# A change to a kernel

A Trainium2 kernel in raw Bass. Each change is traced through the code before it is run; then its result is given, and at the end why.

## The inputs

From the reference program:

~~~python
kernel_name = 'mk_flamingo_gated_d4_seqx_r8_5f686c'
~~~

The reference program's inputs, by name, type and shape:

~~~text
x: float32 [8, 128, 512]
ctx_4096: float32 [8, 128, 512]
mask_BxSxS2_bk0: bool [8, 128, 128]
g_xattn: float32 [4]
g_ffn: float32 [4]
L0_xattn_position_bias: float32 [32, 128, 128]
L0_xattn_ln_weight: float32 [512]
L0_xattn_w_q: float32 [4096, 512]
L0_xattn_w_k: float32 [4096, 512]
L0_xattn_w_v: float32 [4096, 512]
L0_xattn_w_out: float32 [512, 4096]
L0_ffn_W_base: float32 [512, 512]
L0_ffn_b_base: float32 [512]
L0_ffn_W_router: float32 [8, 512]
L0_ffn_A_stack: float32 [8, 16, 512]
L0_ffn_B_stack: float32 [8, 512, 16]
L1_xattn_Wq: float32 [1536, 512]
L1_xattn_Wk: float32 [384, 512]
L1_xattn_Wv: float32 [384, 512]
L1_xattn_Wo: float32 [512, 1536]
L1_ffn_W_base: float32 [512, 512]
L1_ffn_b_base: float32 [512]
L1_ffn_W_gate: float32 [8, 512]
L1_ffn_A: float32 [8, 16, 512]
L1_ffn_B: float32 [8, 512, 16]
L2_xattn_Wq: float32 [512, 512]
L2_xattn_bq: float32 [512]
L2_xattn_Wk: float32 [512, 512]
L2_xattn_bk: float32 [512]
L2_ffn_weight_q: int32 [512, 512]
L2_ffn_scale: float32 [512, 8]
L2_ffn_zp: float32 [512, 8]
L2_ffn_bias: float32 [512]
L3_xattn_Wq: float32 [512, 512]
L3_xattn_bq: float32 [512]
L3_xattn_Wk: float32 [512, 128]
L3_xattn_bk: float32 [128]
L3_xattn_Wv: float32 [512, 128]
L3_xattn_bv: float32 [128]
L3_xattn_Wo: float32 [512, 512]
L3_xattn_bo: float32 [512]
L3_ffn_w_gate: float32 [256, 512]
L3_ffn_s_wgate: float32 [256]
L3_ffn_w_up: float32 [256, 512]
L3_ffn_s_wup: float32 [256]
L3_ffn_w_down: float32 [512, 256]
L3_ffn_s_wdown: float32 [512]
L3_ffn_inv_gate: float32 [512]
L3_ffn_inv_up: float32 [512]
L3_ffn_inv_inter: float32 [256]
~~~

## The kernel

This version passes the check below. Parts that the changes do not touch are left out, as marked.

~~~python
from contextlib import ExitStack
from collections import namedtuple
import concourse.bass as bass
from concourse import mybir
F32 = mybir.dt.float32
F32R = mybir.dt.float32r
BF16 = mybir.dt.bfloat16
U8 = mybir.dt.uint8
U32 = mybir.dt.uint32
I32 = mybir.dt.int32
ALU = mybir.AluOpType
ACT = mybir.ActivationFunctionType
AX_X = mybir.AxisListType.X
P = 128
NB = 8
D = 512
DC = D // P
NPAIR = NB // 2
PT2 = 2 * P
# ... lines 20 to 25 left out
H1, KV1, HD1 = 16, 4, 96
G1 = H1 // KV1
NCH = 3
BLK = P - HD1
# ... lines 30 to 69 left out
PASSES = ((0, 0), (0, 1), (1, 0))
C_PARTS = [(c, slice(h * HT, (h + 1) * HT)) for c in range(2) for h in range(2)] + [(c, slice(0, NB * P)) for c in (2, 3)]
X_ORDER = [b for k in range(NPAIR) for b in (k, k + NPAIR)]
def build(nc, A, out):
    with ExitStack() as ctx:
        sems = {}
        def S(name):
            if name not in sems:
                sems[name] = ctx.enter_context(nc.semaphore(name))
            return sems[name]
        def sb(stack, name, shape, dt=F32):
            return stack.enter_context(nc.sbuf_tensor(name, shape, dt))
        banks2 = [ctx.enter_context(nc.psum_tensor(f"banks{k}", [P, 2, 512], F32)) for k in range(4)]
        def bank(n):
            return banks2[n // 2][:, n % 2, :]
        x_res = sb(ctx, "x_res", [P, NB, D])
# ... lines 86 to 88 left out
        gates = sb(ctx, "gates", [P, 8])
# ... lines 90 to 170 left out
        q1_lo = sb(ctx_f, "q1_part1", [HD1, 2, G1, PT2], F32R)
# ... lines 172 to 211 left out
        k1_lo[3] = sb(ctx_b, "k1_part1_3", [HD1, 2, 2 * P], F32R)
# ... lines 213 to 215 left out
        ctx_1 = ExitStack()
        in_place, raw1 = {}, {}
        for n, cols in (("wq1", H1 * HD1), ("wk1", KV1 * HD1), ("wv1", KV1 * HD1)):
            high_1 = sb(ctx_1, n + "_0", [P, DC, cols], F32R)
            ctx_x = ExitStack()
            raw1[n] = sb(ctx_x, n + "_raw", [P, DC, cols])
            ctx_x.close()
# ... lines 223 to 231 stand in the diff
        ctx_1.close()
        ctx_2 = ExitStack()
        wq3 = sb(ctx_2, "wq3", [P, DC, D])
# ... lines 235 to 240 left out
        ctx_g = ExitStack()
# ... lines 242 to 261 left out
        ctx_x = ExitStack()
# ... lines 263 to 273 left out
        kmask = sb(ctx_p, "kmask", [P, 2, KV3 // 2])
        kmask2 = sb(ctx_p, "kmask2", [P, KV3 // 2])
# ... lines 276 to 321 left out
        def _(sp):
# ... lines 323 to 329 left out
            for half in range(2):
                t = slice(half * HT, (half + 1) * HT)
                sp.dma_start(c_raw[:, 0, t], A["ctxT"][:, 0, t]).then_inc(S(f"c0{'ab'[half]}_loaded"), 16)
# ... lines 333 to 338 left out
            for n in range(2):
                for b in (2 * n, NPAIR + 2 * n):
                    sp.dma_start(x_res[:, b:b + 2, :], x_dram[:, b:b + 2, :]).then_inc(S(f"x{n}_loaded"), 16)
            load("q", A["w0q"][0])
            for k, g in enumerate(("g_xattn", "g_ffn")):
                sp.dma_start(gates[:, 4 * k:4 * k + 4], row(A[g])).then_inc(S("g_loaded"), 16)
# ... lines 345 to 383 left out
            def load_ctx(i):
                sp.dma_start(cTp[:], A["ctxT"][:, :, bass.ds(i * PT2, PT2)]).then_inc(S("cT_ld"), 16)
            load_ffn("f0")
            for k in ("f0", "f1", "f2", "x3"):
                sp.dma_start(tb[k][:], row(A["b_" + k])).then_inc(S("tb_ld"), 16)
            load_ctx(0)
            sp.wait_ge(S("res"), NB)
# ... lines 391 to 402 stand in the diff
            next_ctx(NPAIR, 0)
            for m in "kq":
                sp.dma_start(raw2[m][:], A[f"w{m}2"]).then_inc(S("wkq2_ld"), 16)
# ... lines 406 to 436 left out
            with sp.Fori(0, NB) as b:
                sp.wait_ge(S("res"), NB * L3F + b + 1)
                sp.dma_start(out_dram[:, b, :], x_res[:, b, :]).then_inc(S("stored"), 16)
            sp.wait_ge(S("stored"), 16 * NB)
        @block.gpsimd
        def _(pool):
# ... lines 443 to 446 left out
            pool.affine_select(out=ident[:], in_=ident[:], compare_op=ALU.not_equal, fill=1.0, base=0,
                               pattern=[[-1, P]], channel_multiplier=1).then_inc(S("const_ready"), 1)
            def split(slot, n):
                pool.wait_ge(S(f"w{slot}_hi"), n + PARTS_0[slot])
                pool.tensor_tensor(w_part[slot][1][:], w_raw[slot][:], w_part[slot][0][:].bitcast(F32),
                                   ALU.subtract).then_inc(S(f"w{slot}_lo"), 1)
            for c in range(DC):
                t = slice(c * 2 * P, (c + 1) * 2 * P)
                pool.wait_ge(S("wk_hi"), min(c, 2) + 1)
                pool.tensor_tensor(w_part["k"][1][:, t], w_raw["k"][:, t], w_part["k"][0][:, t].bitcast(F32),
                                   ALU.subtract).then_inc(S("wk_lo"), 1)
            def first_values(c):
                v = V_PARTS[c]
                pool.wait_ge(S("wv_hi"), c + 1)
                pool.tensor_tensor(w_part["v"][1][:, v], w_raw["v"][:, v], w_part["v"][0][:, v].bitcast(F32),
                                   ALU.subtract).then_inc(S("wv_lo"), 1)
# ... lines 463 to 483 left out
            def add_bias(L, i, t, js=(0, 1)):
                for j in js:
                    pool.wait_ge(S("res"), NB * L + 2 * i + j - 1)
                    pool.tensor_tensor(xb[:, j, :], x_res[:, 2 * i + j, :], t[:], ALU.add).then_inc(S("xb_ready"), 1)
# ... lines 488 to 497 left out
            def rest(parts, raw, name, n=1, c0=0, c1=DC):
                pool.wait_ge(S(name + "_hi"), n)
                for c in range(c0, c1):
                    e = pool.tensor_tensor(parts[1][:, c, :], raw[:, c, :], parts[0][:, c, :].bitcast(F32), ALU.subtract)
                if c1 == DC:
                    e.then_inc(S(name + "_lo"), 1)
            def context_rest(n):
                rest(cTpp, cTp, "cT", n + 1)
# ... lines 506 to 514 stand in the diff
            def x1_end():
                pool.wait_ge(S("wkv1_lo"), 2)
                queries_rest(1)
                pool.wait_ge(S("ffn_out"), NB)
                context_rest(0)
# ... lines 520 to 527 stand in the diff
            rest(f1p, ffn["f1"]["base"], "wf")
            def x2_end():
                pool.wait_ge(S("xn_ready"), NB * (L1F - 1) + NB + 2)
                rest(wk2, raw2["k"], "wk2")
                context_rest(NPAIR)
            def x2_weights():
                pool.wait_ge(S("xn_ready"), NB * (L1F - 1) + NB)
                rest(wq2, raw2["q"], "wq2")
# ... lines 536 to 538 left out
            def x2_pool(i, last):
                if not last:
                    rsqrt(NPAIR * (L2X - 1) + i + 2)
                if not (isinstance(i, int) and i + 2 >= NPAIR):
                    context_rest(NPAIR + i + 2)
            pairs_split(pool, x2_pool, lambda: rest(w2, zp2, "wf", 2), nothing, nothing)
            rsqrt(NPAIR * (L2F - 1) + 1)
            pool.wait_ge(S("res"), NB * (L2X + 1))
            pool.memset(kmask[:], 1.0)
            pool.memset(vbd[:], 0.0)
            pool.drain()
            pool.affine_select(out=kmask[:], in_=kmask[:], compare_op=ALU.is_ge, fill=0.0, base=0,
                               pattern=[[-HALF3, 2], [-HD3, KV3 // 2]], channel_multiplier=1)
            pool.drain()
# ... lines 553 to 559 stand in the diff
                pool.tensor_tensor(rstd[:, 2:4], ve[:, 2:4], neg_half[:, 2:4], ALU.pow).then_inc(S("f3_rstd"), 1)
            def f3_smooth(n, j, w):
                pool.wait_ge(S("f3_xh"), 2 * n + j + 1)
                pool.tensor_tensor(xs[:, j, w, :], xh[:, j, :], inv3[:, w, :], ALU.mult).then_inc(S("f3_xs"), 1)
            pool.wait_ge(S("f3_ld"), 9 * 16)
            pool.wait_ge(S("tb_ready"), 2)
            def x3_divide(U, h):
                k = slice(4 * h, 4 * h + 4)
                pool.wait_ge(S("x3_rs"), 2 * U + h + 1)
                pool.tensor_tensor(p3[:, U % 3, k], p3[:, U % 3, k], rs[:, U % 3, k].unsqueeze(2).to_broadcast([P, 4, P]),
                                   ALU.mult).then_inc(S(f"x3_p{h}"), 1)
# ... lines 571 to 608 left out
        def _(act):
            def context_chunk(c, t=slice(0, NB * P), part=""):
                act.wait_ge(S(f"c{c}{part}_loaded"), 16)
                act.activation(cT[0][:, c, t], c_raw[:, c, t], ACT.Copy).then_inc(S("c_hi"), 1)
            def round_w(slot, n):
                act.wait_ge(S(f"w{slot}_ld"), 16 * (n + 1))
                act.activation(w_part[slot][0][:], w_raw[slot][:], ACT.Copy).then_inc(S(f"w{slot}_hi"), 1)
            def round_part(slot, t):
                act.activation(w_part[slot][0][:, t], w_raw[slot][:, t], ACT.Copy).then_inc(S(f"w{slot}_hi"), 1)
            def store_half(dst, src, done):
                act.wait_ge(S("pj"), done)
                act.activation(dst, src, ACT.Copy).then_inc(S("pj_out"), 1)
# ... lines 621 to 624 left out
            def round_q(n):
                act.wait_ge(S("q_sum"), n + 1)
                act.activation(w_part["q"][0][:], w_raw["q"][:], ACT.Copy).then_inc(S("wq_hi"), 1)
# ... lines 628 to 644 left out
            def rows_high(k):
                t = slice(k * P, (k + 1) * P)
                if k == NPAIR - 1:
                    act.wait_ge(S("xw_ready"), 3 * k + 2)
                    act.activation(xT[0][:, 0:2, :, t], stage[k][:, 0:2], ACT.Copy).then_inc(S("x_prep"), 1)
                    act.wait_ge(S("xw_ready"), 3 * k + 3)
                    act.activation(xT[0][:, 2:, :, t], stage[k][:, 2:], ACT.Copy).then_inc(S("x_prep"), 1)
                    return
                act.wait_ge(S("xw_ready"), 3 * k + 3)
                act.activation(xT[0][:, :, :, t], stage[k][:], ACT.Copy).then_inc(S("x_prep"), 1)
# ... lines 655 to 659 left out
            act.wait_ge(S("const_ready"), 1)
# ... lines 661 to 673 left out
            act.activation(gates[:], gates[:], ACT.Tanh).then_inc(S("gates_ready"), 1)
# ... lines 675 to 683 left out
            def store_pT(p, g):
                act.wait_ge(S("tp"), 4 * p + g + 1)
                act.activation(pTA[:, g % 2, :], bank(4), ACT.Copy).then_inc(S("pT_ready"), 1)
            def store_at(p, g):
                act.wait_ge(S("pv"), 4 * p + g + 1)
                act.activation(at_at(0, p, g), bank(5), ACT.Copy).then_inc(S("at_hi"), 1)
# ... lines 690 to 734 left out
            def store_xnT(L, i, js=(0, 1), banks=(0, 1)):
                for j in js:
                    act.wait_ge(S("tr"), NB * (L - 1) + 2 * i + j + 1)
                    src, t = bank(banks[j]).rearrange("p (c t) -> p c t", c=DC), slice(j * P, (j + 1) * P)
                    if L in WHOLE:
                        act.activation(xnT[:, :, t], src, ACT.Copy).then_inc(S("xnT_ready"), 1)
                    if L in PARTS:
                        act.activation(xnTp[0][:, :, t], src, ACT.Copy).then_inc(S("xnT_hi"), 1)
            def high(part, raw, name):
                act.activation(part[:], raw, ACT.Copy).then_inc(S(name + "_hi"), 1)
# ... lines 745 to 749 left out
            def ffn_act(L):
                second = int(L == L1F)
                def body(i, last):
# ... lines 753 to 756 left out
                    for j in range(2):
                        act.wait_ge(S("ffn_hst"), NB * second + 2 * i + j + 1)
                        act.activation(hsT[:, j, :], bank(2 + j)[:, 256:256 + P], ACT.Copy).then_inc(S("ffn_hsT"), 1)
                    store_next(L, i, last)
                return body
            def x1_act(i, last):
                for c in range(NCH):
                    act.wait_ge(S("k1_mm"), NCH * i + c + 1)
                    src = bank(2 + c).rearrange("p (s b t) -> p b s t", s=2, b=2)
                    act.activation(k1[:, c].rearrange("p b (s t) -> p b s t", s=2), src[0:HD1], ACT.Copy)
                    act.activation(k1[c * BLK:(c + 1) * BLK, G1 - 1].rearrange("p b (s t) -> p b s t", s=2), src[HD1:P],
                                   ACT.Copy).then_inc(S("k1_ready"), 1)
                def queries(kv, c0, c1):
                    act.wait_ge(S("q1_mm"), 8 * i + 2 * kv + c0 // 2 + 1)
                    src = bank(6 + c0 // 2).rearrange("p (c t) -> p c t", c=2)
                    act.activation(q1[:, kv % 2, c0:c1, :], src[0:HD1, 0:c1 - c0], ACT.Copy, scale=float(HD1) ** -0.5)
                    for c in range(c0, c1):
                        e = act.activation(q1[c * BLK:(c + 1) * BLK, kv % 2, G1 - 1, :], src[HD1:P, c - c0], ACT.Copy,
                                           scale=float(HD1) ** -0.5)
                    e.then_inc(S("q1_ready"), 1)
                def probs(kv, b):
                    act.wait_ge(S("x1_max"), 8 * i + 2 * kv + b + 1)
                    s = banks2[1 + b][:].rearrange("p a (h k) -> p (a h) k", h=2)
                    for h in range(G1):
                        e = act.activation(p1[:, b, h, :], s[:, h, :], ACT.Exp, bias=nm[:, b, h:h + 1],
                                           accum_out=sm[:, b, h:h + 1])
                        if h % 2:
                            e.then_inc(S("x1_e"), 1)
                def probsT(kv, b):
# ... lines 786 to 809 stand in the diff
                    act.wait_ge(S("ffn_ld"), 128)
                    high(f1p[0], ffn["f1"]["base"][:], "wf")
                store_next(L1X, i, last)
            def x2_queries(i):
                for c in range(DC):
                    if c % 2 == 0:
                        act.wait_ge(S("q2_mm"), 2 * i + c // 2 + 1)
                    e = act.activation(q2[:, c, :], bank(2 + c // 2)[:, (c % 2) * PT2:(c % 2 + 1) * PT2], ACT.Identity,
# ... lines 818 to 823 left out
            def x2_act(i, last):
# ... lines 825 to 829 left out
                for j in range(2):
                    act.wait_ge(S("x2_tp"), 2 * i + j + 1)
                    act.activation(pT2[:, j, :], bank(2 + j)[:, 0:P], ACT.Copy).then_inc(S("x2_pT"), 1)
# ... lines 833 to 836 left out
            def x3_act():
                def queries(i, g0, b):
                    act.wait_ge(S("q3_mm"), 2 * i + g0 // 2 + 1)
                    for g in (g0, g0 + 1):
                        e = act.activation(q3[:, i % 2, g, :], bank(b)[:, (g % 2) * PT2:(g % 2 + 1) * PT2], ACT.Identity,
                                           bias=bq3[:, g:g + 1], scale=float(HD3) ** -0.5)
                    e.then_inc(S("q3_ready"), 1)
# ... lines 844 to 851 left out
                def probsT(U):
                    for h in range(2):
                        act.wait_ge(S("x3_tp"), 2 * U + h + 1)
                        act.activation(pT3[:, U % 2, 4 * h:4 * h + 4, :], bank(h).rearrange("p (h t) -> p h t", h=4), ACT.Copy)\
                           .then_inc(S("x3_pT"), 1)
# ... lines 857 to 875 left out
            def f3_input(i):
                for j in range(2):
                    for w in range(2):
                        act.wait_ge(S("f3_tr"), 4 * i + 2 * j + w + 1)
                        act.activation(qTs[:, w, :, j * P:(j + 1) * P], bank(2 * j + w).rearrange("p (c t) -> p c t", c=DC),
                                       ACT.Copy, bias=-ROUND).then_inc(S("f3_qT"), 1)
# ... lines 882 to 886 left out
            def f3_inner(i):
                for j in range(2):
                    act.wait_ge(S("f3_itr"), 2 * i + j + 1)
                    act.activation(iT[:, j], bank(j)[:, 0:I3].rearrange("p (c t) -> p c t", c=IC3), ACT.Copy,
                                   bias=-ROUND).then_inc(S("f3_iT"), 1)
# ... lines 892 to 898 stand in the diff
                x1_queries(1)
            def x1_keys_values():
                act.wait_ge(S("wkv1_ld"), 32)
# ... lines 902 to 949 left out
        def _(pe):
            pe.sem_inc(S("o_done"), 1)
            pe.wait_ge(S("const_ready"), 1)
# ... lines 953 to 1034 left out
            def head_pair(s):
# ... lines 1036 to 1046 left out
                def queries(m):
                    queries_of(p + 1, m, copies + 3, unit_bank(K_UNITS + m))
# ... lines 1049 to 1204 left out
            def x1_pe(i, last):
                wait_parts(L1X, i, 1)
                for s, t in ((1, xnTp), (0, cTpp)):
                    if s == 0:
                        pe.wait_ge(S("cT_lo"), i + 1)
                    for n in range(NCH):
                        if s == 1 and n == 2:
                            pe.wait_ge(S("res"), NB * L1X)
                        mm = split_product(bank(2 + n)[:, s * PT2:(s + 1) * PT2], lambda l, c: wk1[l][:, c, n * P:(n + 1) * P],
# ... lines 1214 to 1216 left out
                def queries(kv, k0, k1, c0=0, c1=DC):
                    for k in range(k0, k1):
                        n = (NCH * kv + k) * P
                        mm = split_product(bank(6 + k // 2)[:, (k % 2) * PT2:(k % 2 + 1) * PT2],
                                           lambda l, c: wq1[l][:, c, n:n + P], lambda r, c: xnTp[r][:, c, :], c0, c1)
# ... lines 1222 to 1228 stand in the diff
                        if 2 * b + s < NCH:
                            pe.wait_ge(S("k1_lo"), NCH * i + 2 * b + s + 1)
                        mm = split_product(bank(2 + 2 * b + s)[:, 0:KV1 * HD1], lambda l, c: t[l][:, c, b * P:(b + 1) * P],
                                           lambda r, c: wv1[r][:, c, :])
                        mm.then_inc(S("v1_mm"), 1)
                def scores(kv, b):
                    q, k = (q1[:, kv % 2], q1_lo[:, kv % 2]), (k1[:, kv], k1_lo[kv])
# ... lines 1236 to 1241 stand in the diff
                                           stop=n == len(PASSES) - 1)
                    mm.then_inc(S("x1_s"), 1)
                def turn(kv, b):
                    n = 8 * i + 2 * kv + b
                    pe.wait_ge(S("x1_p"), n + 1)
                    for s in range(2):
                        for h in range(G1):
                            mm = pe.transpose(bank(s)[:, h * P:(h + 1) * P], p1[:, b, h, s * P:(s + 1) * P], ident[:])
                        mm.then_inc(S("x1_tp"), 1)
                def attend(kv, b):
                    n, v = 8 * i + 2 * kv + b, (v1[:, b], v1_lo[b])
                    for t in range(2):
                        pe.wait_ge(S("x1_pT_hi"), 2 * n + t + 1)
                        for l in range(2):
                            pe.matmul(bank(2 + 2 * b)[0:HD1], v[l][:, t, kv * HD1:(kv + 1) * HD1], pT1[:, t, :],
                                      start=t == 0 and l == 0, stop=False)
                    for t in range(2):
                        pe.wait_ge(S("x1_pT_lo"), 2 * n + t + 1)
# ... lines 1260 to 1301 stand in the diff
                                       lambda l, c: w[l][:, c, oc * P:(oc + 1) * P], lambda r, c: t[r][:, c, :])
                    if oc % 2 == 1:
                        mm.then_inc(S(done), 1)
# ... lines 1305 to 1538 left out
        def _(dve):
            dve.sem_inc(S("at_lo"), 1)
            dve.sem_inc(S("o_added"), 2)
            def weight_sums(n):
# ... lines 1543 to 1549 left out
                dve.tensor_tensor(w[:, WS4], w[:, W12], w[:, WS2], ALU.subtract).then_inc(S("q_sum"), 1)
            for n, (c, t) in enumerate(C_PARTS):
                dve.wait_ge(S("c_hi"), n + 1)
                dve.tensor_tensor(cT[1][:, c, t], c_raw[:, c, t], cT[0][:, c, t].bitcast(F32),
                                  ALU.subtract).then_inc(S("c_lo"), 1)
# ... lines 1555 to 1617 left out
            def query_sum(first, copies, m, n):
# ... lines 1619 to 1627 left out
                if m == 4:
                    dve.tensor_tensor(q_at(1, 1), q_at(1, 1), bank(n), ALU.add).then_inc(S("q_out"), 1)
# ... lines 1630 to 1637 left out
            def ln_stats(b0, k=0, done="var_ready", j0=0):
# ... lines 1639 to 1644 left out
                dve.tensor_scalar(ve[:, k:k + 2], mv[:, k:k + 2, 1], EPS, None, ALU.add).then_inc(S(done), 1)
            def ln_apply(n, b0):
# ... lines 1647 to 1649 left out
                for j in range(2):
                    dve.tensor_scalar(xn[:, j, :], x_res[:, b0 + j, :], mv[:, j, 0:1], rstd[:, j:j + 1],
                                      ALU.subtract, ALU.mult).then_inc(S("xn_ready"), 1)
            def head_pair(s):
# ... lines 1654 to 1669 left out
                def norm(g):
                    dve.wait_ge(S("e_done"), 4 * p + g + 1)
                    dve.tensor_scalar(rsA[:, g % 2], smA[:, g % 2], SUM_FLOOR, None, ALU.max)
                    dve.drain()
                    dve.reciprocal(rsA[:, g % 2], rsA[:, g % 2])
                    dve.drain()
                    for t in range(4):
                        e = dve.tensor_scalar(s_at(p, g)[:, t, :], s_at(p, g)[:, t, :], rsA[:, g % 2, t:t + 1], None, ALU.mult)
                    e.then_inc(S("p_ready"), 1)
                def rest(g):
# ... lines 1680 to 1682 left out
                def add_out(p, b):
                    dve.wait_ge(S("o_done"), NB * p + b + 2)
                    dve.tensor_tensor(x_res[:, b, :], bank(6 + b % 2), x_res[:, b, :], ALU.add).then_inc(S("o_added"), 1)
# ... lines 1686 to 1688 left out
                def add_gated(p, b, n, done):
                    dve.wait_ge(S("o_done"), NB * p + b + 2)
                    dve.scalar_tensor_tensor(out=x_res[:, b, :], in0=bank(n), scalar=gates[:, 0:1],
                                             in1=x_res[:, b, :], op0=ALU.mult, op1=ALU.add).then_inc(S(done), 1)
# ... lines 1693 to 1763 left out
            def part_lo(L, i, j):
                if L in PARTS:
                    dve.wait_ge(S("xnT_hi"), NB * PARTS[L] + 2 * i + j + 1)
                    t = slice(j * P, (j + 1) * P)
                    dve.tensor_tensor(xnTp[1][:, :, t], bank(j).rearrange("p (c t) -> p c t", c=DC),
                                      xnTp[0][:, :, t].bitcast(F32), ALU.subtract).then_inc(S("xnT_lo"), 1)
# ... lines 1770 to 1772 left out
            def update(i, j, src, gate, add):
                dve.scalar_tensor_tensor(out=x_res[:, 2 * i + j, :], in0=src, scalar=gates[:, gate:gate + 1], in1=add,
                                         op0=ALU.mult, op1=ALU.add).then_inc(S("res"), 1)
            def ffn_dve(L, gate, scaling):
                second = int(L == L1F)
                def body(i, last):
# ... lines 1779 to 1804 left out
                    for j in range(2):
                        dve.scalar_tensor_tensor(out=hs[:, j, :].rearrange("p (e r) -> p e r", e=NE),
                                                 in0=bank(2 + j)[:, NE:NE + P].rearrange("p (e r) -> p e r", e=NE),
                                                 scalar=scaling, in1=oh[:, j, 2, :].unsqueeze(2).to_broadcast([P, NE, RANK]),
                                                 op0=ALU.mult, op1=ALU.mult).then_inc(S("ffn_hs"), 1)
                    next_apply(L, i)
                    if last and L == L0F:
                        for n, (w, raw) in enumerate(((wk1, wk1_raw), (wv1, wv1_raw))):
                            dve.wait_ge(S("wkv1_hi"), n + 1)
                            dve.tensor_tensor(w[1][:], raw[:], w[0][:].bitcast(F32), ALU.subtract).then_inc(S("wkv1_lo"), 1)
# ... lines 1815 to 1823 left out
            def x1_dve(i, last):
                def queries_lo(kv, c0, c1):
                    dve.wait_ge(S("q1_ready"), 8 * i + 2 * kv + c0 // 2 + 1)
                    src, scale = bank(6 + c0 // 2).rearrange("p (c t) -> p c t", c=2), float(HD1) ** -0.5
# ... lines 1828 to 1834 left out
                    e.then_inc(S("q1_lo"), 1)
                next_stats(i)
                for c in range(NCH):
                    dve.wait_ge(S("k1_ready"), NCH * i + c + 1)
                    src, t = bank(2 + c).rearrange("p (s b t) -> p b s t", s=2, b=2), slice(c * BLK, (c + 1) * BLK)
                    by_set = lambda k: k.rearrange("p b (s t) -> p b s t", s=2)
                    dve.tensor_tensor(by_set(k1_lo[c][:]), src[0:HD1], by_set(k1[:, c].bitcast(F32)), ALU.subtract)
                    dve.tensor_tensor(by_set(k1_lo[G1 - 1][t]), src[HD1:P], by_set(k1[t, G1 - 1].bitcast(F32)),
                                      ALU.subtract).then_inc(S("k1_lo"), 1)
                queries_lo(0, 0, 2)
                queries_lo(0, 2, NCH)
                for s in range(2):
                    for b in range(2):
# ... lines 1848 to 1850 left out
                        dve.tensor_tensor(v1_lo[b][:, s, :], bank(2 + 2 * b + s)[:, 0:KV1 * HD1], v1[:, b, s, :].bitcast(F32),
                                          ALU.subtract).then_inc(S("v1_ready"), 1)
                def row_max(kv, b):
                    dve.wait_ge(S("x1_s"), 8 * i + 2 * kv + b + 1)
                    dve.tensor_reduce(nm[:, b, 0:G1], banks2[1 + b][:].rearrange("p a (h k) -> p (a h) k", h=2), AX_X, ALU.max,
                                      negate=True).then_inc(S("x1_max"), 1)
                def norm(kv, b):
                    for h in range(G1):
                        if h % 2 == 0:
                            dve.wait_ge(S("x1_e"), 2 * (8 * i + 2 * kv + b) + h // 2 + 1)
                            dve.reciprocal(rs[:, b, h:h + 2], sm[:, b, h:h + 2])
                            dve.drain()
                        e = dve.tensor_scalar(p1[:, b, h, :], p1[:, b, h, :], rs[:, b, h:h + 1], None, ALU.mult)
                    e.then_inc(S("x1_p"), 1)
                def probs_lo(kv, b):
                    for s in range(2):
# ... lines 1867 to 1894 stand in the diff
            def x2_keys(i):
                for c in range(DC):
                    if c % 2 == 0:
                        dve.wait_ge(S("k2_mm"), 2 * i + c // 2 + 1)
                    dve.tensor_scalar(k2[:, c, :], bank(4 + c // 2)[:, (c % 2) * PT2:(c % 2 + 1) * PT2], bk2[:, c:c + 1], None,
                                      ALU.add).then_inc(S("k2_ready"), 1)
            def x2_dve(i, last):
# ... lines 1902 to 1904 left out
                for j in range(2):
                    dve.wait_ge(S("x2_e"), 2 * i + j + 1)
                    recip_scale(j, 1)
                    dve.tensor_scalar(p2[:, j, :], p2[:, j, :], rs[:, j, 0:1], None, ALU.mult).then_inc(S("x2_p"), 1)
# ... lines 1909 to 1934 left out
            def f3_apply(i):
                dve.wait_ge(S("f3_rstd"), i + 1)
                for j in range(2):
                    dve.tensor_scalar(xh[:, j, :], x_res[:, 2 * i + j, :], mv[:, 2 + j, 0:1], rstd[:, 2 + j:3 + j],
                                      ALU.subtract, ALU.mult).then_inc(S("f3_xh"), 1)
# ... lines 1940 to 1954 left out
            def x3_dve():
                def keys(i):
                    dve.wait_ge(S("kv3_mm"), 2 * i + 1)
                    for j in range(2):
                        dve.scalar_tensor_tensor(out=kbd[:, i % 2, j], in0=bank(6)[:, j * P:(j + 1) * P].unsqueeze(1)
                                                 .to_broadcast([P, KV3 // 2, P]),
                                                 scalar=bk3[:, 0:1], in1=kmask2[:].unsqueeze(2).to_broadcast([P, KV3 // 2, P]),
                                                 op0=ALU.add, op1=ALU.mult).then_inc(S("kv3_ready"), 1)
                def values(i):
                    dve.wait_ge(S("kv3_mm"), 2 * i + 2)
                    for j in range(2):
                        dve.tensor_tensor(vbd[:, j, :].rearrange("p (h n) -> p h n", n=KV3_ROW)[:, :, 0:HD3],
                                          bank(6 if i else 3)[:, PT2 + j * P:PT2 + (j + 1) * P].rearrange("p (h n) -> p h n", n=HD3),
                                          bv3[:].rearrange("p (h n) -> p h n", n=HD3), ALU.add).then_inc(S("kv3_ready"), 1)
                def row_max(U, h):
                    dve.wait_ge(S("x3_s"), 2 * U + h + 1)
                    dve.tensor_reduce(nm[:, U % 3, 4 * h:4 * h + 4], banks2[2 - U % 2][:, h, :].rearrange("p (h k) -> p h k", h=4),
                                      AX_X, ALU.max, negate=True).then_inc(S("x3_max"), 1)
# ... lines 1973 to 1976 left out
                def attended(i, j):
                    dve.wait_ge(S("x3_pv"), U3 * i + G3 * (j + 1))
                    dve.tensor_copy(y3[:, j], bank(6 + j).rearrange("p (g t) -> p g t", g=G3)).then_inc(S("y3_ready"), 1)
# ... lines 1980 to 2093 left out
            def f3_swiglu(i, j0=0, j1=2):
# ... lines 2095 to 2099 left out
                for j in range(j0, j1):
                    dve.scalar_tensor_tensor(out=sg[:, j, :], in0=bank(4 + j)[:, I3:2 * I3], scalar=xsc[:, i, j, 1:2],
                                             in1=sg[:, j, :], op0=ALU.mult, op1=ALU.mult).then_inc(S("f3_g"), 1)
# ... lines 2103 to 2119 left out
            def f3_products(i):
                for j in range(2):
                    dve.wait_ge(S("f3_out"), 2 * i + j + 1)
                    dve.scalar_tensor_tensor(out=x_res[:, 2 * i + j, :], in0=bank((2 if i == NPAIR - 1 else 6) + j),
                                             scalar=isc[:, i, j:j + 1],
                                             in1=x_res[:, 2 * i + j, :], op0=ALU.mult, op1=ALU.add).then_inc(S("res"), 1)
# ... lines 2126 to 2129 left out
            dve.tensor_scalar(bq2[:], bq2[:], float(D) ** -0.5, None, ALU.mult).then_inc(S("scaled"), 1)
# ... lines 2131 to 2134 left out
            def f2_scales():
                dve.drain()
                for c in range(DC):
                    dve.tensor_tensor(zp2[:, c, :], zp2[:, c, :], sc2[:, c, :], ALU.mult)
# ... lines 2139 to 2144 left out
            x2_dve(1, False)
            f2_scales()
            x2_dve(2, False)
            x2_dve(3, True)
# ... lines 2149 to 2155 stand in the diff
            x3_dve()
            dve.drain()
            ln_stats(NB - 2, 2, "f3_var")
            f3_clip(NPAIR - 2, (0,))
# ... lines 2160 to 2190 left out
def kernel(**inputs):
# ... lines 2192 to 2202 left out
    def heads(w):
# ... lines 2204 to 2251 left out
~~~

## The check

Each version is built for the chip and then run in the instruction-level simulator with its race detector on. The run must end, and the outputs must be finite and agree with the reference within bounds. A version can fail by a data race, a semaphore race, a deadlock, NaN or inf, wrong values, a read of memory that it has not written, or a refusal by the build. The simulator fills memory that was never written with NaN and refuses most reads of bytes that still belong to an earlier tile.

## Change 1, to the kernel above

~~~diff
--- before.py
+++ after.py
@@ -223,9 +223,19 @@
             in_place[n] = [high_1, sb(ctx_1, n + "_1", [P, DC, cols], F32R)]
         wq1, wk1, wv1 = (in_place[n] for n in ("wq1", "wk1", "wv1"))
         wq1_raw, wk1_raw, wv1_raw = (raw1[n] for n in ("wq1", "wk1", "wv1"))
-        wo1 = sb(ctx_1, "wo1", [P, NCH * KV1, D])
+        wo1, wo1_raw = [], []
+        for k in range(2):
+            high_1 = sb(ctx_1, f"wo1_0_{k}", [P, NCH, D], F32R)
+            ctx_x = ExitStack()
+            wo1_raw.append(sb(ctx_x, f"wo1_raw_{k}", [P, NCH, D]))
+            ctx_x.close()
+            wo1.append([high_1, sb(ctx_1, f"wo1_1_{k}", [P, NCH, D], F32R)])
         q1 = sb(ctx_1, "q1", [HD1, 2, G1, PT2], F32R)
-        at1 = sb(ctx_1, "at1", [P, NCH * KV1, PT2])
+        at1_hi = sb(ctx_1, "at1_0", [P, 2 * NCH, PT2], F32R)
+        ctx_x = ExitStack()
+        at1_raw = sb(ctx_x, "at1_raw", [P, 2 * NCH, PT2])
+        ctx_x.close()
+        at1 = [at1_hi, sb(ctx_1, "at1_1", [P, 2 * NCH, PT2], F32R)]
         p1 = sb(ctx_1, "p1", [P, 2, G1, 2 * P])
         k1 = sb(ctx_1, "k1", [HD1, KV1, 2, 2 * P], F32R)
         v1 = sb(ctx_1, "v1", [P, 2, 2, KV1 * HD1], F32R)
@@ -391,12 +401,31 @@
             sp.dma_start(wq1_raw[:], A["wq1"]).then_inc(S("wq1_ld"), 16)
             for t, n in ((wk1_raw, "wk1"), (wv1_raw, "wv1")):
                 sp.dma_start(t[:], A[n]).then_inc(S("wkv1_ld"), 16)
-            sp.dma_start(wo1[:], A["wo1"]).then_inc(S("wo1_ld"), 16)
+            def out_weights(n, kv):
+                if not (isinstance(n, int) and n == 0):
+                    sp.wait_ge(S("wo1_ld"), 16 * n)
+                sp.dma_start(wo1_raw[kv % 2][:], A["wo1"][:, NCH * kv:NCH * (kv + 1), :]).then_inc(S("wo1_ld"), 16)
+            out_weights(0, 0)
+            out_weights(1, 1)
             def next_ctx(n, i):
                 sp.wait_ge(S("cT_used"), n)
                 load_ctx(i)
-            with sp.Fori(1, NPAIR) as i:
-                next_ctx(i, i)
+            def second_out_weights(i):
+                sp.wait_ge(S("x1_out"), 4 * i + 2)
+                out_weights(KV1 * i + 2, 2)
+                out_weights(KV1 * i + 3, 3)
+            def next_out_weights(i):
+                sp.wait_ge(S("x1_out"), 4 * i + 4)
+                out_weights(KV1 * i + 4, 0)
+                out_weights(KV1 * i + 5, 1)
+            next_ctx(1, 1)
+            with sp.Fori(0, NPAIR - 2) as i:
+                second_out_weights(i)
+                next_out_weights(i)
+                next_ctx(i + 2, i + 2)
+            second_out_weights(NPAIR - 2)
+            next_out_weights(NPAIR - 2)
+            second_out_weights(NPAIR - 1)
             sp.wait_ge(S("x1_s"), NB * KV1)
             load_ffn("f1")
             sp.wait_ge(S("res"), NB * (L1X + 1))
@@ -506,9 +535,9 @@
                 pool.drain().then_inc(S("cT_used"), 1)
             def queries_rest(kv):
                 k = slice(NCH * P * kv, NCH * P * (kv + 1))
-                pool.wait_ge(S("wq1_hi"), kv + 1)
+                pool.wait_ge(S("w1_hi"), kv + 1)
                 pool.tensor_tensor(wq1[1][:, :, k], wq1_raw[:, :, k], wq1[0][:, :, k].bitcast(F32), ALU.subtract)\
-                    .then_inc(S("wq1_lo"), 1)
+                    .then_inc(S("w1_lo"), 1)
             def x1_first():
                 pool.wait_ge(S("xn_ready"), NB * (L0F - 1) + NB)
                 queries_rest(0)
@@ -520,8 +549,29 @@
                 queries_rest(2)
                 queries_rest(3)
             pairs_split(pool, ffn_pool(L0F, tb["f0"]), nothing, x1_first, x1_end)
+            def out_rest(i, kv):
+                for c in range(NCH):
+                    pool.wait_ge(S("w1_hi"), KV1 + NCH * (KV1 * i + kv) + c + 1)
+                    pool.tensor_tensor(wo1[kv % 2][1][:, c, :], wo1_raw[kv % 2][:, c, :],
+                                       wo1[kv % 2][0][:, c, :].bitcast(F32), ALU.subtract).then_inc(S("w1_lo"), 1)
+            def split_attended(i, kv, b):
+                k, t = slice(NCH * (kv % 2), NCH * (kv % 2) + NCH), slice(b * P, (b + 1) * P)
+                pool.wait_ge(S("x1_ah"), 8 * i + 2 * kv + b + 1)
+                pool.tensor_tensor(at1[0][:, k, t], at1_raw[:, k, t], at1_raw[:, k, t], ALU.max)
+                pool.drain()
+                pool.tensor_tensor(at1[1][:, k, t], at1_raw[:, k, t], at1[0][:, k, t].bitcast(F32),
+                                   ALU.subtract).then_inc(S("x1_at"), 1)
             def x1_pool(i, last):
                 rsqrt(NPAIR * (L1X - 1) + i + 1)
+                out_rest(i, 0)
+                out_rest(i, 1)
+                for kv in range(KV1):
+                    if kv == 2:
+                        out_rest(i, 2)
+                    if kv == 3:
+                        out_rest(i, 3)
+                    for b in range(2):
+                        split_attended(i, kv, b)
                 if not last:
                     context_rest(i + 1)
             pairs_ahead(pool, x1_pool)
@@ -553,7 +603,7 @@
             pool.affine_select(out=kmask[:], in_=kmask[:], compare_op=ALU.is_ge, fill=0.0, base=HD3 - 1,
                                pattern=[[HALF3, 2], [HD3, KV3 // 2]], channel_multiplier=-1)
             pool.drain()
-            pool.tensor_tensor(kmask2[:], kmask[:, 0], kmask[:, 1], ALU.add).then_inc(S("kmask_ready"), 1)
+            pool.tensor_tensor(kmask2[:], kmask[:, 0], kmask[:, 1], ALU.add).then_inc(S("const_ready"), 1)
             pairs_ahead(pool, ffn_pool(L2F, tb["f2"]))
             def f3_rsqrt(n):
                 pool.wait_ge(S("f3_var"), n + 1)
@@ -786,24 +836,40 @@
                     for t in range(2):
                         act.wait_ge(S("x1_tp"), 2 * (8 * i + 2 * kv + b) + t + 1)
                         act.activation(pT1[:, t, :], bank(t), ACT.Copy).then_inc(S("x1_pT_hi"), 1)
+                def out_high(kv):
+                    act.wait_ge(S("wo1_ld"), 16 * (KV1 * i + kv + 1))
+                    for c in range(NCH):
+                        act.activation(wo1[kv % 2][0][:, c, :], wo1_raw[kv % 2][:, c, :], ACT.Copy)\
+                           .then_inc(S("w1_hi"), 1)
                 queries(0, 0, 2)
                 queries(0, 2, NCH)
-                def attended(kv, b):
-                    act.wait_ge(S("x1_pv"), 8 * i + 2 * kv + b + 1)
+                out_high(0)
+                out_high(1)
+                def attended(kv, b, heads=True, rest=True):
                     src, t = bank(2 + 2 * b).rearrange("p (h t) -> p h t", h=G1), slice(b * P, (b + 1) * P)
-                    act.activation(at1[0:HD1, NCH * kv:NCH * kv + NCH, t], src[0:HD1, 0:NCH], ACT.Copy)
-                    if b == 1:
+                    c0 = NCH * (kv % 2)
+                    if heads:
+                        act.wait_ge(S("x1_pv"), 8 * i + 2 * kv + b + 1)
+                        act.activation(at1_raw[0:HD1, c0:c0 + NCH, t], src[0:HD1, 0:NCH], ACT.Copy)
+                    if rest:
                         for c in range(NCH):
-                            e = act.activation(at1[HD1:P, NCH * kv + c, t], src[c * BLK:(c + 1) * BLK, G1 - 1], ACT.Copy)
-                        e.then_inc(S("x1_at1"), 1)
+                            e = act.activation(at1_raw[HD1:P, c0 + c, t], src[c * BLK:(c + 1) * BLK, G1 - 1], ACT.Copy)
+                        e.then_inc(S("x1_ah"), 1)
                 for kv in range(KV1):
+                    more = kv + 1 < KV1
                     probs(kv, 0)
                     probs(kv, 1)
-                    for b in range(2):
-                        probsT(kv, b)
-                        if kv + 1 < KV1:
-                            queries(kv + 1, 2 * b, min(2 * b + 2, NCH))
-                        attended(kv, b)
+                    probsT(kv, 0)
+                    if more:
+                        queries(kv + 1, 0, 2)
+                    if kv >= 2:
+                        out_high(kv)
+                    attended(kv, 0, rest=False)
+                    probsT(kv, 1)
+                    attended(kv, 0, heads=False)
+                    if more:
+                        queries(kv + 1, 2, NCH)
+                    attended(kv, 1)
                 if not last:
                     context_high(i + 1)
                 else:
@@ -892,7 +958,7 @@
             store_xnT(L0F, 0)
             def x1_queries(kv):
                 k = slice(NCH * P * kv, NCH * P * (kv + 1))
-                act.activation(wq1[0][:, :, k], wq1_raw[:, :, k], ACT.Copy).then_inc(S("wq1_hi"), 1)
+                act.activation(wq1[0][:, :, k], wq1_raw[:, :, k], ACT.Copy).then_inc(S("w1_hi"), 1)
             def x1_first():
                 act.wait_ge(S("wq1_ld"), 16)
                 x1_queries(0)
@@ -1222,7 +1288,7 @@
                         if k > 0 and c1 == DC:
                             mm.then_inc(S("q1_mm"), 1)
                 pe.wait_ge(S("res"), NB * L1X + 2 * i)
-                pe.wait_ge(S("wq1_lo"), 1)
+                pe.wait_ge(S("w1_lo"), 1)
                 queries(0, 0, NCH)
                 for s, t in enumerate((cTpp, xnTp)):
                     for b in range(2):
@@ -1236,6 +1302,8 @@
                     for h in range(G1):
                         if h % 2 == 0 and b == 0:
                             pe.wait_ge(S("q1_lo"), 8 * i + 2 * kv + h // 2 + 1)
+                        if h == 0 and kv > 0:
+                            pe.wait_ge(S("x1_ah"), 8 * i + 2 * kv + b - 1)
                         for n, (l, r) in enumerate(PASSES):
                             mm = pe.matmul(bank(2 + 2 * b + h // 2)[:, (h % 2) * PT2:(h % 2 + 1) * PT2],
                                            q[l][:, h, b * P:(b + 1) * P], k[r][:, b, :], start=n == 0,
@@ -1260,42 +1328,61 @@
                         mm = pe.matmul(bank(2 + 2 * b)[0:HD1], v1[:, b, t, kv * HD1:(kv + 1) * HD1], pT1_lo[:, t, :],
                                        start=False, stop=t == 1)
                     mm.then_inc(S("x1_pv"), 1)
-                def project(b, n0, n1):
-                    for n in range(n0, n1):
-                        mm = pe.matmul(bank(6 + b), at1[:, n, b * P:(b + 1) * P], wo1[:, n, :], start=n == 0,
-                                       stop=n == NCH * KV1 - 1)
-                    if n1 == NCH * KV1:
+                def project(kv, b, c0=0, c1=NCH):
+                    pe.wait_ge(S("x1_at"), 8 * i + 2 * kv + b + 1)
+                    pe.wait_ge(S("w1_lo"), KV1 + NCH * (KV1 * i + kv + 1))
+                    if kv == 2 and c0 == 0:
+                        pe.wait_ge(S("q1_lo"), 8 * i + 8)
+                    k = kv % 2
+                    for c in range(c0, c1):
+                        for n, (l, r) in enumerate(PASSES):
+                            mm = pe.matmul(bank(6 + b), at1[l][:, NCH * k + c, b * P:(b + 1) * P], wo1[k][r][:, c, :],
+                                           start=k == 0 and c == 0 and n == 0,
+                                           stop=k == 1 and c == NCH - 1 and n == len(PASSES) - 1)
+                    if k == 1:
                         mm.then_inc(S("x1_out"), 1)
                 for kv in range(KV1):
+                    more = kv + 1 < KV1
                     for b in range(2):
                         if kv == 0:
                             pe.wait_ge(S("v1_ready"), 4 * i + 3 + b)
-                        else:
-                            pe.wait_ge(S(f"x1_at{b}"), 4 * i + kv)
                         scores(kv, b)
-                    more = kv + 1 < KV1
-                    if more:
-                        pe.wait_ge(S("wq1_lo"), kv + 2)
+                        if kv == 1 and b == 0:
+                            pe.wait_ge(S("w1_lo"), kv + 2)
+                            queries(kv + 1, 0, 1, 0, 2)
+                        if kv == 2:
+                            project(0, b)
+                            project(1, b)
+                        if kv == 3 and b == 0:
+                            project(2, 0, 0, 2)
+                    if kv == 0:
+                        pe.wait_ge(S("w1_lo"), kv + 2)
                         queries(kv + 1, 0, 2)
                         queries(kv + 1, 2, NCH, 0, 1)
-                    else:
-                        pe.wait_ge(S("wo1_ld"), 16)
-                        project(0, 0, 2 * NCH - 1)
+                    if kv == 1:
+                        queries(kv + 1, 0, 1, 2, DC)
+                        queries(kv + 1, 1, 2)
+                        queries(kv + 1, 2, NCH, 0, 1)
+                    if kv == 3:
+                        project(2, 0, 2, NCH)
+                        project(2, 1, 0, 1)
                     for b in range(2):
                         turn(kv, b)
-                        if more:
+                        if kv < 2:
                             queries(kv + 1, 2, NCH, b + 1, 2 * b + 2)
-                        else:
-                            project(0, 2 * (NCH + b) - 1, 2 * (NCH + b) + 1)
+                        if kv == 2 and b == 0:
+                            pe.wait_ge(S("w1_lo"), kv + 2)
+                            pe.wait_ge(S("x1_added"), 2 * i + 1)
+                            queries(kv + 1, 0, 2)
+                        if kv == 2 and b == 1:
+                            pe.wait_ge(S("x1_added"), 2 * i + 2)
+                            queries(kv + 1, 2, NCH)
+                        if kv == 3:
+                            project(2, 1, b + 1, b + 2)
                         attend(kv, b)
-                project(0, 2 * NCH + 3, NCH * (KV1 - 1))
-                pe.wait_ge(S("x1_at0"), 4 * i + 4)
-                project(0, NCH * (KV1 - 1), NCH * KV1)
-                project(1, 0, 2 * NCH - 1)
+                project(3, 0)
                 turn_next(L1X, i, last)
-                project(1, 2 * NCH - 1, NCH * (KV1 - 1))
-                pe.wait_ge(S("x1_at1"), 4 * i + 4)
-                project(1, NCH * (KV1 - 1), NCH * KV1)
+                project(3, 1)
             def x2_product(w, t, b0, done, chunks=range(DC)):
                 for oc in chunks:
                     mm = split_product(bank(b0 + oc // 2)[:, (oc % 2) * PT2:(oc % 2 + 1) * PT2],
@@ -1867,28 +1954,33 @@
                         dve.wait_ge(S("x1_pT_hi"), 2 * (8 * i + 2 * kv + b) + s + 1)
                         dve.tensor_tensor(pT1_lo[:, s, :], bank(s), pT1[:, s, :].bitcast(F32), ALU.subtract)\
                            .then_inc(S("x1_pT_lo"), 1)
-                def attended(kv):
-                    dve.wait_ge(S("x1_pv"), 8 * i + 2 * kv + 1)
-                    src, t = bank(2).rearrange("p (h t) -> p h t", h=G1), slice(0, P)
-                    for c in range(NCH):
-                        e = dve.tensor_copy(at1[HD1:P, NCH * kv + c, t], src[c * BLK:(c + 1) * BLK, G1 - 1])
-                    e.then_inc(S("x1_at0"), 1)
+                def add_out(b):
+                    dve.wait_ge(S("x1_out"), 4 * i + b + 1)
+                    dve.scalar_tensor_tensor(out=x_res[:, 2 * i + b, :], in0=bank(6 + b), scalar=gates[:, 1:2],
+                                             in1=x_res[:, 2 * i + b, :], op0=ALU.mult, op1=ALU.add).then_inc(S("x1_added"), 1)
                 for kv in range(KV1):
+                    more = kv + 1 < KV1
                     row_max(kv, 0)
-                    row_max(kv, 1)
-                    norm(kv, 0)
-                    norm(kv, 1)
+                    if kv != 2:
+                        row_max(kv, 1)
+                        norm(kv, 0)
+                        norm(kv, 1)
+                    else:
+                        norm(kv, 0)
+                        add_out(0)
+                        row_max(kv, 1)
+                        norm(kv, 1)
+                        add_out(1)
                     probs_lo(kv, 0)
-                    if kv + 1 < KV1:
+                    if more:
                         queries_lo(kv + 1, 0, 2)
                     probs_lo(kv, 1)
-                    attended(kv)
-                    if kv + 1 < KV1:
+                    if more:
                         queries_lo(kv + 1, 2, NCH)
                 dve.wait_ge(S("x1_pv"), 8 * i + 8)
                 next_apply(L1X, i)
                 for j in range(2):
-                    dve.wait_ge(S("x1_out"), 2 * i + j + 1)
+                    dve.wait_ge(S("x1_out"), 4 * i + j + 3)
                     update(i, j, bank(6 + j), 1, x_res[:, 2 * i + j, :])
                     if j == 0:
                         next_lo(L1X, i, last)
@@ -2149,7 +2241,7 @@
             pairs_split(dve, f2_dve, nothing, nothing, nothing)
             dve.wait_ge(S("x3_ld"), 7 * 16)
             dve.tensor_scalar(tb["x3"][:], tb["x3"][:], gates[:, 3:4], None, ALU.mult).then_inc(S("tb_ready"), 1)
-            dve.wait_ge(S("kmask_ready"), 1)
+            dve.wait_ge(S("const_ready"), 2)
             dve.tensor_scalar(bq3[:], bq3[:], float(HD3) ** -0.5, None, ALU.mult).then_inc(S("scaled"), 1)
             dve.wait_ge(S("f3_ld"), 9 * 16)
             dve.tensor_scalar(sd3[:], sd3[:], gates[:, 7:8], None, ALU.mult).then_inc(S("f3_ws"), 1)
~~~

### Trace

1. Hunks in order.
   - SBUF: `wo1` becomes two hi/lo pairs of `[P, 3, 512]`, with raw overlaid on lo. `at1` becomes `[P, 6, PT2]` hi plus lo/raw.
   - SP: quarter loads of `wo1` on `wo1_ld`, gated by `x1_out`; context loads are interleaved.
   - Pool: `wq1_hi/lo` become `w1_hi/lo`; `out_rest` and `split_attended` (`x1_at`) are new; `kmask_ready` becomes `const_ready`.
   - ACT: `out_high` is new, and `attended` is split into heads and rest, on `x1_ah`.
   - PE: `scores` waits on `x1_ah`; `project` is per kv, three passes, in banks 6/7; the queries are rescheduled.
   - DVE: `attended` goes; `add_out` (`x1_added`) is new; the final `x1_out` counts change.

2. Space and names. Old `wo1` is 12·512·4 = 24 KiB; new is 4·6 KiB = 24 KiB. Old `at1` is 12·256·4 = 12 KiB; new is 6 + 6 KiB. Later overlays keep their addresses. Five semaphore names go (`wq1_hi`, `wq1_lo`, `x1_at0`, `x1_at1`, `kmask_ready`) and five come (`w1_hi`, `w1_lo`, `x1_ah`, `x1_at`, `x1_added`), so the total is unchanged.

3. Can a `wo1` load overwrite live lo data? `wo1_ld` is serialised by `wait_ge(wo1_ld, 16*n)`, so two DMAs never share a count in flight. The Trainium skill's DMA page warns about exactly that sharing. `second_out_weights(0)` waits for `x1_out` 2, the end of `project(1,1)`, then writes raw[0] and raw[1] as n = 2, 3. `next_out_weights(0)` waits for 4, the end of `project(3,1)`, and loads n = 4, 5. A middle trip, i=1, waits for 6 and 8. The tail gives second(2) at 10, next(2) at 12 and second(3) at 14, with n = 14, 15. The final projection on slot k always comes before the count waited for.

4. Do the shared counters match? `w1_hi` has four query parts, then 3 per quarter, all on ACT. Pool waits `4 + 3*(4i+kv)+c+1`. `w1_lo` is all Pool; `project` waits `4 + 3*(4i+kv+1)`, so i=0, kv=0 gives 7 and i=3, kv=3 gives 52 = 4 + 48. The query waits 1, 2, 3 and 4 come first on Pool.

5. `at1_raw` contents. Heads write partitions 0..95 of chunks c0..c0+2, and rest writes 96..127 of each chunk, so every byte is written before `x1_ah`. Pool waits `8i+2kv+b+1`, takes max(raw, raw) into F32R, drains, and subtracts in place over the raw bytes. Pool touches SBUF only. Partition starts 0, 32, 64 and 96 are the ones used before.

6. Is slot 0 still being read when kv=2 refills it? ACT `attended(2,0)` waits `x1_pv` 8i+5. PE emits `attend(2,0)` after `project(0,·)` and `project(1,·)`, which sit in the kv=2 score loop. PE matmuls complete in order by the Trainium skill's TensorE page. Slot 1 for kv=3 closes the same way, and in the next pair `project(2)` and `project(3)` come before any new `attend`.

7. Banks 2 and 4. ACT reads the rest of b=0 late, after `probsT(kv,1)`. Could `scores(kv+1,0)` overwrite bank 2? It waits for `x1_ah` 8i+2(kv+1)-1 = 8i+2kv+1, exactly b=0's rest. For b=1 it is 8i+2kv+2, guarding bank 4. Across pairs, `project(3,b)` waits `x1_at`, which follows `x1_ah`, before the next keys use these banks.

8. Banks 6 and 7. `scores(2,0)` waits `q1_lo` 8i+6, so the kv=2 queries have been evacuated before `project(0,0)`. `project(1,b)` closes the first half and raises `x1_out` to 4i+1, 4i+2. `queries(3,0,2)` needs `x1_added` 2i+1 for bank 6, and `queries(3,2,3)` needs 2i+2 for bank 7. `project(2,·)` restarts with a start flag after `q1_lo` 8i+8. Its chunks are b=0: 0,1 then 2; b=1: 0, then 1, 2. `project(3,b)` raises `x1_out` to 4i+3, 4i+4, which `update` waits for; the next pair's queries wait on `res`.

9. Split queries for kv+1=2: bank 6 columns 0:256 take c 0,1, then `scores(1,1)` runs in banks 4/5, then c 2,3, and only then k=1 starts in the same bank. Does the second start clear an open group? No: k=0 is complete, and the PSUM page says only the bits are cleared. `q1_mm` still rises twice per kv.

10. Deadlock at kv=2.
   - DVE does `row_max(2,0)`, `norm(2,0)`, then `add_out(0)`, waiting for `project(1,0)`. That needs `x1_at` 8i+3 and `w1_lo` 4+3(4i+2). Pool supplies both before reaching `out_rest(i,2)`.
   - PE then issues `scores(2,1)`, the b=1 projections and `turn(2,0)`, whose `x1_p` is already given.
   - ACT `out_high(2)` waits for the load gated by `x1_out` 4i+2, already reached on PE.

11. Deadlock at kv=3. `project(2,0,0,2)` needs `out_rest(i,2)` and `split_attended(2,0)`, fed by ACT's kv=2 trip. `project(2,1,0,1)` needs `split_attended(2,1)`, which is before `out_rest(i,3)` on Pool. Only then does `turn(3,0)` release `probsT(3,0)` and `out_high(3)`. No cycle.

12. SP order. `next_ctx(2,2)` follows `x1_out` 4 and needs `cT_used` 2 from Pool's `context_rest(1)`, whose data came with `next_ctx(1,1)`. Pair 1's second quarters sit behind it, but Pool finishes `context_rest(1)` before pair 1 gets there. The f1 load still waits for `x1_s` 32, and `wo1`/`at1` were live at that point before as well.

13. DVE read-after-write on `x_res`: the Vector page warns that queue order alone is not enough. `add_out(0)` and `add_out(1)` are followed by drains inside `norm(2,1)` and `norm(3,·)` before `update` reads. Gate 1 is applied to both halves, so the sum is linear and complete.

14. `const_ready` 2: both printed increments are Pool's, in order, and the early waits ask for 1. Some setup lines are left out, but nothing printed adds a third.

15. No fault was found. The riskiest access is ACT's late read of bank 2 for the fourth head, closed by `pe.wait_ge(S("x1_ah"), 8 * i + 2 * kv + b - 1)`. The forecast is a pass, with residual risk in the left-out lines and F32R builder rules.

Verdict before the run: it passes the check (chance of passing: 87 in 100).

### Result

The version was refused by the build.

~~~text
AssertionError: tensor_tensor on nc.gpsimd: max with in0 dt.float32, in1 dt.float32 and out dt.float32r has no Pool-engine datapath: with a floating-point out the Pool engine runs only pow, or add, subtract and mult on floating-point inputs (neuron-cc: NCC_IBIR766 "the Pool engine only supports pow/add/subtract/mult for float TensorTensor", or NCC_IXCG966 / NCC_IXCG083 when in0 is a 32- or 64-bit integer); use nc.vector.tensor_tensor
  line 577, in _: pairs_ahead(pool, x1_pool)
  line 317, in pairs_ahead: body(i, False)
  line 574, in x1_pool: split_attended(i, kv, b)
  line 560, in split_attended: pool.tensor_tensor(at1[0][:, k, t], at1_raw[:, k, t], at1_raw[:, k, t], ALU.max)
~~~

## Trying a fix

The build names `nc.gpsimd`: a `max` whose two inputs are `float32` and whose output is `float32r` has no Pool datapath. With a floating-point output, a `tensor_tensor` on Pool runs only `pow`, or `add`, `subtract` and `mult` on floating-point inputs. Line 560 of the message is the first `pool.tensor_tensor` of `split_attended`, added by the change. It takes `at1_raw` twice with `ALU.max` merely to round it into `at1[0]`, declared `F32R`. The following `ALU.subtract` is legal.

A repair must supply the rounded high part before that subtraction. The message suggests the Vector engine, but ACT already holds the source in PSUM and rounds `k1`, `q1` and `wo1` by `ACT.Copy`. Writing both `at1[0]` and `at1_raw` there needs no constant tile or new semaphore. `x1_ah` then covers both copies. No other printed Pool instruction pairs `max` with a floating-point output.

~~~diff
--- before.py
+++ after.py
@@ -558,6 +558,4 @@
                 k, t = slice(NCH * (kv % 2), NCH * (kv % 2) + NCH), slice(b * P, (b + 1) * P)
                 pool.wait_ge(S("x1_ah"), 8 * i + 2 * kv + b + 1)
-                pool.tensor_tensor(at1[0][:, k, t], at1_raw[:, k, t], at1_raw[:, k, t], ALU.max)
-                pool.drain()
                 pool.tensor_tensor(at1[1][:, k, t], at1_raw[:, k, t], at1[0][:, k, t].bitcast(F32),
                                    ALU.subtract).then_inc(S("x1_at"), 1)
@@ -851,8 +849,10 @@
                     if heads:
                         act.wait_ge(S("x1_pv"), 8 * i + 2 * kv + b + 1)
-                        act.activation(at1_raw[0:HD1, c0:c0 + NCH, t], src[0:HD1, 0:NCH], ACT.Copy)
+                        for dst in (at1[0], at1_raw):
+                            act.activation(dst[0:HD1, c0:c0 + NCH, t], src[0:HD1, 0:NCH], ACT.Copy)
                     if rest:
                         for c in range(NCH):
-                            e = act.activation(at1_raw[HD1:P, c0 + c, t], src[c * BLK:(c + 1) * BLK, G1 - 1], ACT.Copy)
+                            for dst in (at1[0], at1_raw):
+                                e = act.activation(dst[HD1:P, c0 + c, t], src[c * BLK:(c + 1) * BLK, G1 - 1], ACT.Copy)
                         e.then_inc(S("x1_ah"), 1)
                 for kv in range(KV1):
~~~

The refused instruction disappears, and Pool keeps a legal subtraction. ACT now writes the high slot, but only after `x1_pv`, which PE raises after the projections that last read that slot. The final rest copy still raises `x1_ah` once, so every count stays the same, and both PSUM reads precede the release of banks 2 and 4. No space is added. The build stopped early, so a race or refusal later in the change may still show. Chance of passing: 77 in 100.

The patched version passed the check.

The run confirms that the refusal is gone and that the version passes the check; it was not run on a chip. The patch cures the fault for the check: ACT does the rounding in place of Pool. It gives up that share of Pool's work and makes ACT read each attended block from PSUM twice. `x1_ah` now also covers the extra copies, so PE's `scores` wait for them. No other printed place needs mending.

## Why change 1 failed

The deciding rule is the build's own, about the operation, the engine and the dtypes of the operands, so waits, counts and memory play no part in it. Before the change, `at1` was a plain float32 tile. ACT and DVE filled it by copies, and PE multiplied it as it stood. It had no high part to round, and Pool did not touch it.

On a chip. The build refuses this version, so no program exists and nothing reaches a chip.

On a chip. The build refuses this version, so no program exists and nothing reaches a chip.

The trace in hindsight. Step 5 went wrong. It describes the max and adds "Pool touches SBUF only" and a remark on partition starts: memory and partition starts were checked, but the operation was never tested for the engine. The printed code gave a warning: the other printed Pool `tensor_tensor` calls use subtract, add, mult or pow, and this `ALU.max` is the only max among them.

Step 15 went wrong as well: it found no fault, forecast a pass and named the late bank read as the riskiest access. It did mention "F32R builder rules" as residual risk, but the reported restriction concerns the operation and holds for any floating-point output. The patched version keeps an `F32R` high part and passes. Step 7's guard of that bank read, the PE wait on `x1_ah`, stands unchanged in it.

To carry over. When a change adds a `tensor_tensor` on the Pool engine with a floating-point output, check its ALU operation against the set the build allows there (pow, or add, subtract and mult on floating-point inputs) as well as its memory and dtypes; a lone `ALU.max` among subtracts deserves that check first.
